# A change to a kernel

A Trainium2 kernel in raw Bass. Each change is traced through the code before it is run; then its result is given, and at the end why.

## The inputs

The reference program's inputs, by name, type and shape:

~~~text
x: float32 [1250, 512]
src: int32 [20000]
dst: int32 [20000]
L0_gnn_adj_norm_sp: float32 [1]
L0_gnn_W: float32 [512, 512]
L0_gnn_b: float32 [512]
L0_gnn_gamma: float32 [512]
L0_gnn_beta: float32 [512]
L0_ffn_router_w: float32 [512, 16]
L0_ffn_router_b: float32 [16]
L0_ffn_w1: float32 [16, 512, 256]
L0_ffn_b1: float32 [16, 256]
L0_ffn_w2: float32 [16, 256, 512]
L0_ffn_b2: float32 [16, 512]
L1_gnn_W_qkv: float32 [1536, 512]
L1_gnn_b_qkv: float32 [1536]
L1_gnn_W_ff: float32 [512, 512]
L1_gnn_b_ff: float32 [512]
L1_ffn_ln_scale: float32 [512]
L1_ffn_ln_bias: float32 [512]
L1_ffn_shared_in_w: float32 [2048, 512]
L1_ffn_shared_out_w: float32 [512, 1024]
L1_ffn_shared_out_b: float32 [512]
L1_ffn_expert_in_w: float32 [2048, 512]
L1_ffn_expert_out_weight: float32 [8, 512, 1024]
L1_ffn_expert_out_bias: float32 [8, 512]
L1_ffn_group_gate_w: float32 [2, 512]
L1_ffn_expert_gate_w: float32 [8, 512]
L1_ffn_group_bias: float32 [2]
L1_ffn_expert_bias: float32 [8]
~~~

## The kernel

This version passes the check below. Parts that the changes do not touch are left out, as marked.

~~~python
import numpy as np
import concourse.bass as bass
from concourse import mybir
from contextlib import ExitStack
F32 = mybir.dt.float32
BF16 = mybir.dt.bfloat16
F16 = mybir.dt.float16
U16 = mybir.dt.uint16
I32 = mybir.dt.int32
ALU = mybir.AluOpType
ACT = mybir.ActivationFunctionType
AX = mybir.AxisListType
N = 1250
D = 512
E = 20000
TP = 125
NT = N // TP
ET = E // TP
DC = D // 128
SPANS = [(0, 500), (500, 500), (1000, 250)]
# ... lines 21 to 23 left out
R1, H1 = 16, 256
TOP1 = 4
HEADS, DK = 8, 64
H2 = 1024
G2, EG2 = 2, 4
R2 = G2 * EG2
TOP2 = 2
class OnChip:
    pass
def blocks5(ap):
    return ap.rearrange("p (a b) -> p a b", b=256)[:, :, 0:250]
def five(ap):
    return ap.rearrange("p (a b) -> p a b", b=250)
def adjacency_stage(nc, k, d):
# ... lines 38 to 44 stand in the diff
        edges_f = sb("edges_f", [HALF, 2, 2, TP], F32)
        bounds_q = sb("bounds_q", [HALF, 2, 2], F32)
        spread = sb("spread", [HALF, 2, 2, HALF], F32)
        src_e = sb("src_e", [TP, ET], F32)
        dst_e = sb("dst_e", [TP, ET], F32)
# ... lines 50 to 57 left out
        before = sb("before", [NT, NT], F32)
# ... lines 59 to 62 left out
        RING = 4
# ... lines 64 to 82 left out
        table_done = sem("table_done")
# ... lines 84 to 88 left out
        turned = sem("turned")
        turned_copied = sem("turned_copied")
        with nc.Block() as block:
# ... lines 92 to 103 left out
            def _(pool):
# ... lines 105 to 114 left out
                pool.affine_select(out=k.IDENT[:, :], in_=k.IDENT[:, :], compare_op=ALU.not_equal, fill=1.0,
                                   base=0, pattern=[[-1, 128]], channel_multiplier=1).then_inc(ident_done, 1)
                pool.affine_select(out=before[:, :], in_=before[:, :], compare_op=ALU.is_gt, fill=0.0,
                                   base=0, pattern=[[1, NT]], channel_multiplier=-1).then_inc(ident_done, 1)
# ... lines 119 to 263 left out
def normalise_rows_vector(nc, k, dve, src, dst, s, done):
# ... lines 265 to 272 left out
    for t in range(NT):
        nc.vector.tensor_scalar(dst[:, t, :], src[:, t, :], k.MV[:, t, 0:1], k.RSTD[:, t:t + 1],
                                ALU.subtract, ALU.mult).then_inc(done, 1)
# ... lines 276 to 278 left out
def turn_rows_tensor(nc, k, pe, banks, rows_done, turned, taken):
    for t in range(NT):
        pe.wait_ge(rows_done, t + 1)
        if t >= len(banks):
            pe.wait_ge(taken, t - len(banks) + 1)
        for c in range(DC):
            last = nc.tensor.transpose(banks[t % len(banks)][:, c * TP:(c + 1) * TP],
                                       k.XN[:, t, c * 128:(c + 1) * 128], k.IDENT[0:TP, 0:TP])
        last.then_inc(turned, 1)
def turn_rows_scalar(nc, k, act, banks, turned, taken):
    for t in range(NT):
        act.wait_ge(turned, t + 1)
        nc.scalar.activation(k.XT[:, :, t * TP:(t + 1) * TP],
                             banks[t % len(banks)][:, 0:DC * TP].rearrange("p (c n) -> p c n", n=TP),
                             ACT.Copy).then_inc(taken, 1)
def norm_semaphores(sem, name):
    s = OnChip()
    s.stats, s.moments, s.std, s.rstd = sem(name + "_stats"), sem(name + "_moments"), sem(name + "_std"), sem(name + "_rstd")
    return s
# ... lines 298 to 304 stand in the diff
        column_var = pb("column_var", [128, 512], F32)
        SQ = ctx.enter_context(nc.sbuf_tensor("SQ", [TP, 2, D], F32))
        GAIN = ctx.enter_context(nc.sbuf_tensor("GAIN", [TP, D], F32))
        MEAN = ctx.enter_context(nc.sbuf_tensor("MEAN", [TP, D], F32))
        norm = norm_semaphores(sem, "g")
        rows_done, agg_mm, agg_taken = sem("g_rows_done"), sem("agg_mm"), sem("agg_taken")
# ... lines 311 to 314 left out
        with nc.Block() as block:
            @block.vector
            def _(dve):
# ... lines 318 to 320 left out
                dve.wait_ge(agg_taken, 3 * DC)
                for t in range(NT):
                    dve.wait_ge(z_mm, t + 1)
                    nc.vector.tensor_tensor(Z[:, t, :], bank[t % 6][0:TP, :], k.ROWS[:, 0, :], ALU.add).then_inc(z_done, 1)
                dve.wait_ge(mean_mm, 1)
                nc.vector.tensor_scalar(MEAN[:, :], column_mean[0:TP, :], 1.0 / N, None, ALU.mult).then_inc(mean_done, 1)
# ... lines 327 to 397 left out
                for t in range(NT):
                    pe.wait_ge(squared, t + 1)
                    nc.tensor.matmul(column_var[0:TP, :], k.ONES[0:TP, 0:TP], SQ[:, t % 2, :], start=t == 0,
                                     stop=t == NT - 1).then_inc(var_mm, 1)
GROUP = 256
# ... lines 403 to 411 stand in the diff
        self.RANK = sb("RANK", [TP, NT, experts], F32)
        self.SEL = sb("SEL", [TP, NT, experts], F32)
        self.GATE = sb("GATE", [TP, NT, experts], F32)
        self.SLOT = sb("SLOT", [TP, NT, experts], F32)
        self.PICK = sb("PICK", [TP, top, NT, experts], F32)
        self.WORK = sb("WORK", [TP, top, NT, experts], F32)
        self.PAIR = sb("PAIR", [TP, experts, experts], F32)
        self.OVER = sb("OVER", [TP, experts, 4], F32)
        self.TOTAL = sb("TOTAL", [TP, experts], F32)
        self.TAB = sb("TAB", [TP, 3, experts], F32)
        self.TABI = sb("TABI", [1, 3, experts], I32)
        self.AT = sb("AT", [TP, top, NT], F32)
        self.INDEX = sb("INDEX", [TP, top, NT], I32)
        self.WEIGHT = sb("WEIGHT", [TP, top, NT], F32)
        self.lower_done, self.selected, self.counted = sem("lower_done"), sem("selected"), sem("counted")
        self.step, self.table_done, self.index_done = sem("step"), sem("table_done"), sem("index_done")
    def gpsimd(self, nc, pool):
        pool.memset(self.LOWER[:, :, :], 1.0).then_inc(self.lower_done, 1)
        pool.memset(self.EARLIER[:, :], 1.0).then_inc(self.lower_done, 1)
        pool.wait_ge(self.lower_done, 2)
        pool.affine_select(out=self.LOWER[:, :, :], in_=self.LOWER[:, :, :], compare_op=ALU.is_gt, fill=0.0, base=0,
                           pattern=[[1, self.R], [-1, self.R]], channel_multiplier=0).then_inc(self.lower_done, 1)
        pool.affine_select(out=self.EARLIER[:, :], in_=self.EARLIER[:, :], compare_op=ALU.is_gt, fill=0.0, base=0,
                           pattern=[[1, TP]], channel_multiplier=-1).then_inc(self.lower_done, 1)
    def tensor(self, nc, pe, k, places, totals):
        R = self.R
        pe.wait_ge(self.lower_done, 4)
        pe.wait_ge(self.selected, 1)
        flat = self.SEL[:, :, :].rearrange("p t e -> p (t e)")
        nc.tensor.matmul(places[0:TP, 0:NT * R], self.EARLIER[:, :], flat, start=True, stop=False)
        for s in range(1, NT):
            nc.tensor.matmul(places[0:TP, s * R:NT * R], k.ONES[0:TP, 0:TP], flat[:, 0:(NT - s) * R], start=False, stop=s == NT - 1)
        for t in range(NT):
            last = nc.tensor.matmul(totals[0:TP, 0:R], k.ONES[0:TP, 0:TP], self.SEL[:, t, :], start=t == 0, stop=t == NT - 1)
        last.then_inc(self.counted, 1)
    def vector(self, nc, dve, places, totals):
        R, K = self.R, self.K
        n = [0]
        def chain(instruction):
            n[0] += 1
            instruction.then_inc(self.step, 1)
            dve.wait_ge(self.step, n[0])
# ... lines 454 to 467 left out
        nc.vector.tensor_copy(self.TABI[:, :, :], self.TAB[0:1, :, :]).then_inc(self.table_done, 1)
# ... lines 469 to 475 left out
        nc.vector.tensor_copy(self.INDEX[:, :, :], self.AT[:, :, :]).then_inc(self.index_done, 1)
# ... lines 477 to 479 left out
    def row(self, engine, e):
        return engine.value_load(self.TABI[0:1, 0, bass.ds(e, 1)], min_val=0, max_val=N * self.K)
    def groups(self, engine, e):
        return engine.value_load(self.TABI[0:1, 1, bass.ds(e, 1)], min_val=1, max_val=(N + GROUP - 1) // GROUP)
    def base(self, engine, e):
        return engine.value_load(self.TABI[0:1, 2, bass.ds(e, 1)], min_val=0, max_val=groups_max(self.R, self.K) - 1)
def mixture_stage(nc, k, d):
# ... lines 487 to 493 stand in the diff
    rows_in = nc.dram_tensor("m_rows_in", (N * TOP1 + 5 * GROUP, D), F32, kind="Internal").ap()
    rows_out = nc.dram_tensor("m_rows_out", (N * TOP1 + 5 * GROUP, D), F32, kind="Internal").ap()
    with ctx:
        W1 = [sb(f"W1_{p}", [128, DC, H1], F32) for p in range(2)]
        W2 = [sb(f"W2_{p}", [128, HC, D], F32) for p in range(2)]
        B1 = [sb(f"B1_{p}", [128, HC], F32) for p in range(2)]
        SLOTS = sb("SLOTS", [128, SB, D], F32)
        SLOTST = sb("SLOTST", [128, DC, GROUP], F32)
        HID = sb("HID", [128, HC, GROUP], F32)
        OUT = sb("OUT", [128, SB, D], F32)
        RES = sb("RES", [TP, BACK, D], F32)
        ZERO = sb("ZERO", [128, D], F32)
        B2 = sb("B2", [R1, D], F32)
        RW = sb("RW", [128, DC, R1], F32)
        RB = sb("RB", [TP, R1], F32)
        LG = sb("LG", [TP, NT, R1], F32)
# ... lines 510 to 516 stand in the diff
        rows_done, turned, taken = sem("m_rows_done"), sem("m_turned"), sem("m_taken")
        w_ready = [sem(f"w_ready{p}") for p in range(2)]
        small_in, logit_mm, zero_done, pad_in = sem("small_in"), sem("logit_mm"), sem("zero_done"), sem("pad_in")
        vstep, shifted, exped, gates = sem("m_vstep"), sem("shifted"), sem("exped"), sem("gates")
        gates_turned, gates_copied, bias_mm, bias_added = sem("gates_turned"), sem("gates_copied"), sem("bias_mm"), sem("bias_added")
        sent, slots_in = sem("m_sent"), sem("slots_in")
        slots_turned, slots_copied, hid_mm, hid_done = sem("slots_turned"), sem("slots_copied"), sem("hid_mm"), sem("hid_done")
        y_mm, y_copied, out_stored, pool_passed = sem("y_mm"), sem("y_copied"), sem("out_stored"), sem("m_pool_passed")
        passed = sem("m_passed")
        back_in = [sem(f"back_in{i}") for i in range(BACK)]
        back_added = sem("back_added")
        w1v = d["w1"].rearrange("e (c p) h -> e p c h", p=128)
        w2v = d["w2"].rearrange("e (c p) f -> e p c f", p=128)
        with nc.Block() as block:
            @block.sync
            def _(sp):
                sp.dma_start(RW[:, :, :], d["router_w"].rearrange("(c p) e -> p c e", p=128)).then_inc(small_in, 16)
                sp.dma_start(RB[:, :], d["router_b"].rearrange("(a n) -> a n", a=1).to_broadcast([TP, R1])).then_inc(small_in, 16)
                sp.dma_start(B2[:, :], d["b2"]).then_inc(small_in, 16)
                sp.wait_ge(zero_done, 1)
                for s in range(SB):
                    sp.dma_start(rows_in[N * TOP1 + 128 * s:N * TOP1 + 128 * (s + 1), :], ZERO[:, :]).then_inc(pad_in, 16)
# ... lines 539 to 541 left out
                with sp.Fori(0, R1) as e:
                    row, groups, base = D1.row(sp, e), D1.groups(sp, e), D1.base(sp, e)
# ... lines 544 to 546 left out
                last_base, last_groups = D1.base(sp, R1 - 1), D1.groups(sp, R1 - 1)
# ... lines 548 to 552 left out
            def _(pool):
# ... lines 554 to 567 left out
                with pool.Fori(1, R1 // 2) as u:
                    for p in range(2):
                        done = D1.base(pool, 2 * u + p - 1)
# ... lines 571 to 573 left out
                last_base, last_groups = D1.base(pool, R1 - 1), D1.groups(pool, R1 - 1)
# ... lines 575 to 583 left out
            def _(dve):
# ... lines 585 to 590 left out
                mine = LG[:, :, :].unsqueeze(3).to_broadcast([TP, NT, R1, R1])
                other = LG[:, :, :].unsqueeze(2).to_broadcast([TP, NT, R1, R1])
                beat = BEAT[:, 0, :, :].rearrange("p t (i j) -> p t i j", j=R1)
# ... lines 594 to 642 left out
            def _(act):
# ... lines 644 to 651 left out
                def copy_slots(g):
                    act.wait_ge(slots_turned, g + 2)
                    for s in range(SB):
                        nc.scalar.activation(SLOTST[:, :, s * 128:(s + 1) * 128], tbank[s][:, :].rearrange("p (c n) -> p c n", n=128),
                                             ACT.Copy).then_inc(slots_copied, 1)
                act.sem_inc(out_stored, 16)
                copy_slots(0)
                with act.Fori(0, R1 // 2) as u:
                    for p in range(2):
                        row, groups, base = D1.row(act, 2 * u + p), D1.groups(act, 2 * u + p), D1.base(act, 2 * u + p)
# ... lines 662 to 671 left out
            def _(pe):
# ... lines 673 to 695 left out
                def turn_slots(g):
                    pe.wait_ge(slots_in, 16 * g + 16)
                    for s in range(SB):
                        for c in range(DC):
                            last = nc.tensor.transpose(tbank[s][:, c * 128:(c + 1) * 128], SLOTS[:, s, c * 128:(c + 1) * 128], k.IDENT[:, :])
                    last.then_inc(slots_turned, 1)
                turn_slots(0)
                with pe.Fori(0, R1 // 2) as u:
                    for p in range(2):
                        groups, base = D1.groups(pe, 2 * u + p), D1.base(pe, 2 * u + p)
                        with pe.Fori(base, base + groups) as g:
                            pe.wait_ge(w_ready[p], 48 * u + 48)
                            pe.wait_ge(slots_copied, SB * g + SB)
# ... lines 709 to 714 left out
                            pe.wait_ge(hid_done, HC * g + HC)
                            for s in range(SB):
                                pe.wait_ge(y_copied, SB * g + s + 1)
                                for h in range(HC):
                                    last = nc.tensor.matmul(ybank[s][:, :], HID[:, h, s * 128:(s + 1) * 128], W2[p][:, h, :],
                                                            start=h == 0, stop=h == HC - 1)
                                last.then_inc(y_mm, 1)
def attention_stage(nc, k, d):
# ... lines 723 to 729 stand in the diff
    with ctx:
        WQKV = sb("WQKV", [128, 3, DC, 128], F32)
        WFF = sb("WFF", [128, D], F32)
        BQK = sb("BQK", [128, 2], F32)
# ... lines 734 to 750 left out
        rows_done, turned, taken = sem("a_rows_done"), sem("a_turned"), sem("a_taken")
# ... lines 752 to 758 left out
        bank = lambda i: score[:, 512 * i:512 * (i + 1)] if i < 3 else turn[:, i - 3, :]
        turn_banks = [bank(i) for i in range(6)]
        with nc.Block() as block:
# ... lines 762 to 856 left out
            def _(pe):
# ... lines 858 to 861 left out
                with pe.Fori(0, PAIRS) as i:
# ... lines 863 to 919 left out
                    for t in range(NT):
# ... lines 921 to 923 left out
                            pe.wait_ge(ff_added, NT * i + t - 2 + 3)
                        nc.tensor.matmul(bank(t % 3)[0:TP, :], MSGT[:, t * TP:(t + 1) * TP], WFF[:, :], start=True, stop=True).then_inc(ff_mm, 1)
                pe.wait_ge(ff_added, NT * PAIRS + 3)
def feedforward_stage(nc, k, d):
# ... lines 928 to 966 stand in the diff
            @block.sync
            def _(sp):
                for j, row in enumerate((d["ln_scale"], d["ln_bias"], d["shared_out_b"])):
                    sp.dma_start(ROW[:, j, :], row.rearrange("(a n) -> a n", a=1).to_broadcast([TP, D])).then_inc(small_in, 16)
# ... lines 971 to 1002 stand in the diff
                dve.wait_ge(rows1, NT)
                normalise_rows_vector(nc, k, dve, k.XN, k.XN, norm2, rows2)
                dve.wait_ge(small_in, 96)
                for t in range(NT):
                    dve.wait_ge(rows2, t + 1)
                    nc.vector.tensor_tensor(k.XN[:, t, :], k.XN[:, t, :], ROW[:, 0, :], ALU.mult).then_inc(scaled_rows, 1)
                for t in range(NT):
                    dve.wait_ge(scaled_rows, t + 1)
                    nc.vector.tensor_tensor(k.XN[:, t, :], k.XN[:, t, :], ROW[:, 1, :], ALU.add).then_inc(rows_done, 1)
                n = [0]
                def chain(instruction):
                    n[0] += 1
                    instruction.then_inc(vs, 1)
                    dve.wait_ge(vs, n[0])
                dve.wait_ge(logit_mm, 1)
# ... lines 1018 to 1024 left out
                chain(nc.vector.tensor_tensor(P4[:, 2, :, :], P4[:, 0, :, :], P4[:, 1, :, :], ALU.add))
                chain(nc.vector.tensor_reduce(COL[:, 0, :], P4[:, 2, :, :], AX.X, ALU.max))
                chain(nc.vector.tensor_tensor(P4[:, 0, :, :], P4[:, 2, :, :], COL[:, 0, :].unsqueeze(2).to_broadcast([TP, NT, EG2]), ALU.subtract))
                dve.wait_ge(exped, 1)
                chain(nc.vector.tensor_reduce(COL[:, 0, :], P4[:, 1, :, :], AX.X, ALU.add))
# ... lines 1030 to 1047 stand in the diff
                chain(nc.vector.tensor_scalar(COL[:, 1, :], COL[:, 0, :], 1e-8, None, ALU.add))
# ... lines 1049 to 1105 stand in the diff
                    for c in range(DC):
# ... lines 1107 to 1159 stand in the diff
        def _(sp):
            sp.dma_start(d["out"].rearrange("(t p) c -> p t c", p=TP), k.X[:, :, :]).then_inc(stored, 16)
            sp.wait_ge(stored, 16)
def program(nc, d):
    with ExitStack() as ctx:
        sb = lambda n, s, t: ctx.enter_context(nc.sbuf_tensor(n, s, t))
        k = OnChip()
        k.X = sb("X", [TP, NT, D], F32)
        k.XN = sb("XN", [TP, NT, D], F32)
        k.XT = sb("XT", [128, DC, N], F32)
        k.IDENT = sb("IDENT", [128, 128], F32)
# ... lines 1171 to 1176 left out
        k.x_in = ctx.enter_context(nc.semaphore("x_in"))
        k.gnn_w_in = ctx.enter_context(nc.semaphore("gnn_w_in"))
        stop = d.get("stop", 4)
        with ExitStack() as graph:
            k.A16 = graph.enter_context(nc.sbuf_tensor("A16", [TP, NT, N], U16))
            k.M = graph.enter_context(nc.sbuf_tensor("M", [TP, NT, N], BF16))
            with ExitStack() as gnn:
# ... lines 1184 to 1191 stand in the diff
            if stop == 2:
                return finish_stage(nc, k, d)
            attention_stage(nc, k, d)
            if stop == 3:
                return finish_stage(nc, k, d)
# ... lines 1197 to 1235 left out
~~~

## The check

Each version is built for the chip and then run in the instruction-level simulator with its race detector on. The run must end, and the outputs must be finite and agree with the reference within bounds. A version can fail by a data race, a semaphore race, a deadlock, NaN or inf, wrong values, a read of memory that it has not written, or a refusal by the build. The simulator fills memory that was never written with NaN and refuses most reads of bytes that still belong to an earlier tile.

## Change 1, to the kernel above

~~~diff
--- before.py
+++ after.py
@@ -38,7 +38,7 @@
     ctx = ExitStack()
     sb = lambda n, s, t: ctx.enter_context(nc.sbuf_tensor(n, s, t))
     pb = lambda n, s, t: ctx.enter_context(nc.psum_tensor(n, s, t))
-    sem = lambda n: ctx.enter_context(nc.semaphore(n))
+    sem = lambda n: nc.alloc_semaphore(name=n)
     HALF = ET // 2
     with ctx:
         edges_i = sb("edges_i", [HALF, 2, 2, TP], I32)
@@ -298,7 +298,7 @@
 def graph_stage(nc, k, d):
     ctx = ExitStack()
     pb = lambda n, s, t: ctx.enter_context(nc.psum_tensor(n, s, t))
-    sem = lambda n: ctx.enter_context(nc.semaphore(n))
+    sem = lambda n: nc.alloc_semaphore(name=n)
     with ctx:
         bank = [pb(f"gbank{i}", [128, 512], F32) for i in range(6)]
         column_mean = pb("column_mean", [128, 512], F32)
@@ -403,9 +403,9 @@
 def groups_max(experts, top):
     return N * top // GROUP + experts
 class Dispatch:
-    def __init__(self, nc, ctx, name, experts, top):
+    def __init__(self, nc, k, ctx, name, experts, top):
         sb = lambda n, s, t: ctx.enter_context(nc.sbuf_tensor(name + n, s, t))
-        sem = lambda n: ctx.enter_context(nc.semaphore(name + n))
+        sem = lambda n: nc.alloc_semaphore(name=name + n)
         self.R, self.K = experts, top
         self.LOWER = sb("LOWER", [TP, experts, experts], F32)
         self.EARLIER = sb("EARLIER", [TP, TP], F32)
@@ -487,7 +487,7 @@
     ctx = ExitStack()
     sb = lambda n, s, t: ctx.enter_context(nc.sbuf_tensor(n, s, t))
     pb = lambda n, s, t: ctx.enter_context(nc.psum_tensor(n, s, t))
-    sem = lambda n: ctx.enter_context(nc.semaphore(n))
+    sem = lambda n: nc.alloc_semaphore(name=n)
     HC = H1 // 128
     SB = GROUP // 128
     BACK = 8
@@ -510,7 +510,7 @@
         GT = sb("GT", [R1, N], F32)
         COL = sb("COL", [TP, 3, NT], F32)
         BEAT = sb("BEAT", [TP, 2, NT, R1 * R1], F32)
-        D1 = Dispatch(nc, ctx, "m_", R1, TOP1)
+        D1 = Dispatch(nc, k, ctx, "m_", R1, TOP1)
         bank = [pb(f"mbank{i}", [128, 512], F32) for i in range(8)]
         ybank, tbank, hbank = bank[0:4], bank[4:6], bank[6:8]
         norm = norm_semaphores(sem, "m")
@@ -723,7 +723,7 @@
     ctx = ExitStack()
     sb = lambda n, s, t: ctx.enter_context(nc.sbuf_tensor(n, s, t))
     pb = lambda n, s, t: ctx.enter_context(nc.psum_tensor(n, s, t))
-    sem = lambda n: ctx.enter_context(nc.semaphore(n))
+    sem = lambda n: nc.alloc_semaphore(name=n)
     PAIRS = HEADS // 2
     UNITS = 2 * NT
     SCALE = 1.0 / float(np.sqrt(DK))
@@ -928,39 +928,57 @@
     ctx = ExitStack()
     sb = lambda n, s, t: ctx.enter_context(nc.sbuf_tensor(n, s, t))
     pb = lambda n, s, t: ctx.enter_context(nc.psum_tensor(n, s, t))
-    sem = lambda n: ctx.enter_context(nc.semaphore(n))
+    sem = lambda n: nc.alloc_semaphore(name=n)
     HC = H2 // 128
+    HALF = H2 // 512
     GE = G2 + R2
+    SB = GROUP // 128
+    BACK = 8
+    RING = 3
+    rows_in = nc.dram_tensor("f_rows_in", (N * TOP2 + 5 * GROUP, H2), F32, kind="Internal").ap()
+    rows_out = nc.dram_tensor("f_rows_out", (N * TOP2 + 5 * GROUP, D), F32, kind="Internal").ap()
     with ctx:
         WIN = [sb(f"WIN{p}", [128, 2, DC, 128], F32) for p in range(2)]
         WOUT = [sb(f"WOUT{p}", [128, HC, D], F32) for p in range(2)]
         HID = sb("HID2", [128, HC, N], F32)
-        SILU = [sb(f"SILU{p}", [128, 500], F32) for p in range(2)]
+        HIDN = sb("HIDN", [TP, RING, H2], F32)
+        SILU = [sb(f"SILU{p}", [128, 512], F32) for p in range(2)]
+        LATE = sb("LATE", [128, 9216], F32)
+        WEX = LATE[:, 0:2 * H2 * DC].rearrange("p (c f) -> p c f", c=DC)
+        SLOTS = LATE[:, 0:SB * H2].rearrange("p (s f) -> p s f", s=SB)
+        SLOTST = LATE[:, 2048:2048 + HC * GROUP].rearrange("p (c n) -> p c n", c=HC)
+        OUT = LATE[:, 4096:4096 + SB * D].rearrange("p (s f) -> p s f", s=SB)
+        RES = LATE[0:TP, 5120:5120 + BACK * D].rearrange("p (b f) -> p b f", b=BACK)
         ROW = sb("ROW2", [TP, 3, D], F32)
         GW = sb("GW", [128, DC, GE], F32)
         GB = sb("GB", [TP, GE], F32)
         EB = sb("EB", [R2, D], F32)
         LG = sb("LG2", [TP, NT, GE], F32)
-        BEST = sb("BEST", [TP, 3, NT], F32)
+        BEST = sb("BEST", [TP, 2, NT], F32)
         P4 = sb("P4", [TP, 4, NT, EG2], F32)
         COL = sb("COL2", [TP, 3, NT], F32)
         RANK = sb("RANK2", [TP, NT, EG2], F32)
         BEAT = sb("BEAT2", [TP, 2, NT, EG2 * EG2], F32)
         LOWER = sb("LOWER2", [TP, EG2, EG2], F32)
-        GATE = sb("GATE2", [TP, NT, R2], F32)
-        CNT = sb("CNT", [TP, NT, R2], F32)
-        CT = sb("CT", [R2, N], F32)
+        CT = k.XN[0:R2, :, :].rearrange("p t c -> p (t c)")[:, 0:N]
+        D2 = Dispatch(nc, k, ctx, "f_", R2, TOP2)
         bank = [pb(f"fbank{i}", [128, 512], F32) for i in range(8)]
         norm, norm2 = norm_semaphores(sem, "f"), norm_semaphores(sem, "f2")
         rows1, rows2, scaled_rows, rows_done = sem("f_rows1"), sem("f_rows2"), sem("f_scaled"), sem("f_rows_done")
         turned, taken = sem("f_turned"), sem("f_taken")
-        small_in, lower_done, lower_half, logit_mm = sem("f_small_in"), sem("f_lower"), sem("f_lower_half"), sem("f_logit_mm")
+        small_in, lower_done, compared, logit_mm, zero_done, pad_in = sem("f_small_in"), sem("f_lower"), sem("f_compared"), sem("f_logit_mm"), sem("f_zero"), sem("f_pad_in")
         win_in = [sem(f"win_in{p}") for p in range(2)]
         wout_in = [sem(f"wout_in{p}") for p in range(2)]
-        vs, exped, gates, shared_bias = sem("f_vs"), sem("f_exped"), sem("f_gates"), sem("shared_bias")
+        wex_in = sem("wex_in")
+        vs, exped, shared_bias = sem("f_vs"), sem("f_exped"), sem("shared_bias")
         cnt_turned, cnt_copied, cb_mm, cb_added = sem("cnt_turned"), sem("cnt_copied"), sem("cb_mm"), sem("cb_added")
-        in_mm, silu_done, hid_done, y_mm, y_added = sem("in_mm"), sem("silu_done"), sem("f_hid_done"), sem("f_y_mm"), sem("f_y_added")
-        stored = sem("stored")
+        ex_mm, ex_silu, ex_done, sent = sem("ex_mm"), sem("ex_silu"), sem("ex_done"), sem("f_sent")
+        in_mm, silu_done, hid_done, shared_mm, shared_added = sem("in_mm"), sem("silu_done"), sem("f_hid_done"), sem("shared_mm"), sem("shared_added")
+        slots_in = [sem(f"f_slots_in{s}") for s in range(SB)]
+        slots_turned, slots_copied = [sem(f"f_slots_turned{s}") for s in range(SB)], [sem(f"f_slots_copied{s}") for s in range(SB)]
+        y_mm, y_copied, out_stored, passed = sem("f_y_mm"), sem("f_y_copied"), sem("f_out_stored"), sem("f_passed")
+        back_in = [sem(f"f_back_in{i}") for i in range(BACK)]
+        back_added, stored = sem("f_back_added"), sem("stored")
         winv = d["in_w"].rearrange("w (c p) (s j q) -> w j p s c q", p=128, s=2, q=128)
         woutv = d["out_w"].rearrange("e (j p) f -> e p j f", p=128)
         with nc.Block() as block:
@@ -971,32 +989,73 @@
                 sp.dma_start(GW[:, :, :], d["gate_w"].rearrange("(c p) e -> p c e", p=128)).then_inc(small_in, 16)
                 sp.dma_start(GB[:, :], d["gate_b"].rearrange("(a n) -> a n", a=1).to_broadcast([TP, GE])).then_inc(small_in, 16)
                 sp.dma_start(EB[:, :], d["expert_out_b"]).then_inc(small_in, 16)
+                for c in range(DC):
+                    sp.dma_start(WEX[:, c, :], d["in_w"][1, 128 * c:128 * (c + 1), :]).then_inc(wex_in, 16)
+                sp.wait_ge(zero_done, 1)
+                for s in range(SB):
+                    sp.dma_start(rows_in[N * TOP2 + 128 * s:N * TOP2 + 128 * (s + 1), :], HID[:, 0, 0:H2]).then_inc(pad_in, 16)
                 sp.dma_start(WOUT[0][:, :, :], woutv[0]).then_inc(wout_in[0], 16)
-                for part in range(2):
-                    for j in range(HC):
-                        n, p = HC * part + j, j % 2
-                        if n >= 2:
-                            sp.wait_ge(in_mm, 6 * (n - 1))
-                        for s in range(2):
-                            sp.dma_start(WIN[p][:, s, :, :], winv[part, j, :, s]).then_inc(win_in[p], 16)
-                with sp.Fori(0, R2 // 2) as u:
-                    for p in range(2):
-                        sp.wait_ge(y_mm, NT * (2 * u + p + 1))
-                        sp.dma_start(WOUT[1 - p][:, :, :], woutv[bass.ds(2 * u + p + 1, 1)].rearrange("o p j f -> p (o j) f")).then_inc(wout_in[1 - p], 16)
-                for t in range(NT):
-                    sp.wait_ge(y_added, NT * R2 + t + 1 + 4)
+                sp.dma_start(WOUT[1][:, :, :], woutv[1]).then_inc(wout_in[1], 16)
+                for j in range(HC):
+                    if j >= 2:
+                        sp.wait_ge(in_mm, 6 * (j - 1))
+                    for s in range(2):
+                        sp.dma_start(WIN[j % 2][:, s, :, :], winv[0, j, :, s]).then_inc(win_in[j % 2], 16)
+                sp.wait_ge(pad_in, 16 * SB)
+                sp.wait_ge(D2.table_done, 1)
+                sp.wait_ge(sent, 16 * TOP2 * NT)
+                sp.wait_ge(ex_mm, 2 * HALF * NT)
+                with sp.Fori(0, R2) as e:
+                    row, groups, base = D2.row(sp, e), D2.groups(sp, e), D2.base(sp, e)
+                    with sp.Fori(0, groups) as j:
+                        for s in range(SB):
+                            sp.wait_ge(slots_turned[s], base + j + 1)
+                            sp.dma_start(SLOTS[:, s, :], rows_in[bass.ds(row + GROUP * j + 128 * s, 128), :]).then_inc(slots_in[s], 16)
+                last_base, last_groups = D2.base(sp, R2 - 1), D2.groups(sp, R2 - 1)
+                for s in range(SB):
+                    sp.wait_ge(slots_turned[s], last_base + last_groups + 1)
+                    sp.dma_start(SLOTS[:, s, :], rows_in[0:128, :]).then_inc(slots_in[s], 16)
+                sp.wait_ge(slots_turned[SB - 1], last_base + last_groups + 2)
+                sp.sem_inc(passed, 1)
+                for t in range(NT):
+                    sp.wait_ge(back_added, TOP2 * (t + 1))
                     sp.dma_start(d["out"][t * TP:(t + 1) * TP, :], k.X[:, t, :]).then_inc(stored, 16)
                 sp.wait_ge(stored, 16 * NT)
             @block.gpsimd
             def _(pool):
+                pool.memset(HID[:, 0, 0:H2], 0.0).then_inc(zero_done, 1)
                 pool.memset(LOWER[:, :, :], 1.0).then_inc(lower_done, 1)
                 pool.wait_ge(lower_done, 1)
                 pool.affine_select(out=LOWER[:, :, :], in_=LOWER[:, :, :], compare_op=ALU.is_gt, fill=0.0, base=0,
                                    pattern=[[1, EG2], [-1, EG2]], channel_multiplier=0).then_inc(lower_done, 1)
+                D2.gpsimd(nc, pool)
                 pool.wait_ge(small_in, 96)
                 pool.wait_ge(rows1, NT)
                 for t in range(NT):
                     pool.tensor_tensor(k.X[:, t, :], k.X[:, t, :], ROW[:, 2, :], ALU.add).then_inc(shared_bias, 1)
+                pool.wait_ge(D2.index_done, 1)
+                for t in range(NT):
+                    pool.wait_ge(ex_done, HALF * (t + 1))
+                    for r in range(TOP2):
+                        pool.indirect_dma_start(rows_in[0:N * TOP2, :], bass.IndirectOffsetOnAxis(D2.INDEX[:, r, t:t + 1], 0),
+                                                HIDN[:, t % RING, :], None).then_inc(sent, 16)
+                pool.wait_ge(shared_mm, NT)
+                pool.dma_start(WOUT[0][:, :, :], woutv[2]).then_inc(wout_in[0], 16)
+                with pool.Fori(1, R2 // 2) as u:
+                    for p in range(2):
+                        done = D2.base(pool, 2 * u + p - 1)
+                        pool.wait_ge(y_mm, SB * done + SB)
+                        pool.sem_inc(passed, 1)
+                        pool.dma_start(WOUT[1 - p][:, :, :], woutv[bass.ds(2 * u + p + 1, 1)].rearrange("o p j f -> p (o j) f")).then_inc(wout_in[1 - p], 16)
+                last_base, last_groups = D2.base(pool, R2 - 1), D2.groups(pool, R2 - 1)
+                pool.wait_ge(out_stored, 16 * (last_base + last_groups) + 16)
+                pool.sem_inc(passed, 1)
+                for n in range(NT * TOP2):
+                    t, r = divmod(n, TOP2)
+                    if n >= BACK:
+                        pool.wait_ge(back_added, n - BACK + 1)
+                    pool.indirect_dma_start(RES[:, n % BACK, :], None, rows_out[0:N * TOP2, :],
+                                            bass.IndirectOffsetOnAxis(D2.INDEX[:, r, t:t + 1], 0)).then_inc(back_in[n % BACK], 16)
             @block.vector
             def _(dve):
                 normalise_rows_vector(nc, k, dve, k.X, k.XN, norm, rows1)
@@ -1030,18 +1089,20 @@
                 chain(nc.vector.reciprocal(COL[:, 1, :], COL[:, 0, :]))
                 chain(nc.vector.tensor_tensor(P4[:, 2, :, :], P4[:, 1, :, :], COL[:, 1, :].unsqueeze(2).to_broadcast([TP, NT, EG2]), ALU.mult))
                 dve.wait_ge(lower_done, 2)
-                for t in range(NT):
-                    mine = P4[:, 2, t, :].unsqueeze(2).to_broadcast([TP, EG2, EG2])
-                    other = P4[:, 2, t, :].unsqueeze(1).to_broadcast([TP, EG2, EG2])
-                    beat = BEAT[:, 0, t, :].rearrange("p (i j) -> p i j", j=EG2)
-                    same = BEAT[:, 1, t, :].rearrange("p (i j) -> p i j", j=EG2)
-                    nc.vector.tensor_tensor(beat, other, mine, ALU.is_gt).then_inc(lower_half, 1)
-                    nc.vector.tensor_tensor(same, other, mine, ALU.is_equal).then_inc(lower_half, 1)
-                dve.wait_ge(lower_half, 2 * NT)
+                mine = P4[:, 2, :, :].unsqueeze(3).to_broadcast([TP, NT, EG2, EG2])
+                other = P4[:, 2, :, :].unsqueeze(2).to_broadcast([TP, NT, EG2, EG2])
+                nc.vector.tensor_tensor(BEAT[:, 0, :, :].rearrange("p t (i j) -> p t i j", j=EG2), other, mine, ALU.is_gt).then_inc(compared, 1)
+                nc.vector.tensor_tensor(BEAT[:, 1, :, :].rearrange("p t (i j) -> p t i j", j=EG2), other, mine, ALU.is_equal).then_inc(compared, 1)
+                dve.wait_ge(compared, 2)
                 chain(nc.vector.tensor_tensor(BEAT[:, 1, :, :], BEAT[:, 1, :, :],
                                               LOWER[:, :, :].rearrange("p i j -> p (i j)").unsqueeze(1).to_broadcast([TP, NT, EG2 * EG2]), ALU.mult))
                 chain(nc.vector.tensor_tensor(BEAT[:, 0, :, :], BEAT[:, 0, :, :], BEAT[:, 1, :, :], ALU.add))
                 chain(nc.vector.tensor_reduce(RANK[:, :, :], BEAT[:, 0, :, :].rearrange("p t (i j) -> p t i j", j=EG2), AX.X, ALU.add))
+                chain(nc.vector.tensor_scalar(COL[:, 0:2, :], BEST[:, :, :], float(-EG2), float(EG2), ALU.mult, ALU.add))
+                for g in range(2):
+                    chain(nc.vector.tensor_tensor(D2.RANK[:, :, EG2 * g:EG2 * (g + 1)], RANK[:, :, :],
+                                                  COL[:, g, :].unsqueeze(2).to_broadcast([TP, NT, EG2]), ALU.add))
+                nc.vector.tensor_scalar(D2.SEL[:, :, :], D2.RANK[:, :, :], TOP2 - 0.5, None, ALU.is_lt).then_inc(D2.selected, 1)
                 chain(nc.vector.tensor_scalar(RANK[:, :, :], RANK[:, :, :], TOP2 - 0.5, None, ALU.is_lt))
                 chain(nc.vector.tensor_tensor(P4[:, 0, :, :], P4[:, 2, :, :], RANK[:, :, :], ALU.mult))
                 chain(nc.vector.tensor_reduce(COL[:, 0, :], P4[:, 0, :, :], AX.X, ALU.add))
@@ -1049,57 +1110,91 @@
                 chain(nc.vector.reciprocal(COL[:, 2, :], COL[:, 1, :]))
                 chain(nc.vector.tensor_tensor(P4[:, 3, :, :], P4[:, 0, :, :], COL[:, 2, :].unsqueeze(2).to_broadcast([TP, NT, EG2]), ALU.mult))
                 for g in range(2):
-                    best = BEST[:, g, :].unsqueeze(2).to_broadcast([TP, NT, EG2])
-                    nc.vector.tensor_tensor(GATE[:, :, EG2 * g:EG2 * (g + 1)], P4[:, 3, :, :], best, ALU.mult).then_inc(gates, 1)
-                    nc.vector.tensor_tensor(CNT[:, :, EG2 * g:EG2 * (g + 1)], RANK[:, :, :], best, ALU.mult).then_inc(gates, 1)
+                    chain(nc.vector.tensor_tensor(D2.GATE[:, :, EG2 * g:EG2 * (g + 1)], P4[:, 3, :, :],
+                                                  BEST[:, g, :].unsqueeze(2).to_broadcast([TP, NT, EG2]), ALU.mult))
+                def expert_rows(t):
+                    if t >= RING:
+                        dve.wait_ge(sent, 16 * TOP2 * (t - RING + 1))
+                    for h in range(HALF):
+                        m = HALF * t + h
+                        dve.wait_ge(ex_silu, m + 1)
+                        dve.wait_ge(ex_mm, 2 * m + 2)
+                        nc.vector.tensor_tensor(HIDN[:, t % RING, 512 * h:512 * (h + 1)], SILU[m % 2][0:TP, :], bank[2 * (m % 3) + 1][0:TP, :],
+                                                ALU.mult).then_inc(ex_done, 1)
+                expert_rows(0)
+                D2.vector(nc, dve, bank[6], bank[7])
+                for t in range(1, NT):
+                    expert_rows(t)
+                m = 0
+                for j in range(HC):
+                    for c0, w in SPANS:
+                        dve.wait_ge(silu_done, m + 1)
+                        dve.wait_ge(in_mm, 2 * m + 2)
+                        nc.vector.tensor_tensor(HID[:, j, c0:c0 + w], SILU[m % 2][:, 0:w], bank[2 * (m % 2) + 1][:, 0:w], ALU.mult).then_inc(hid_done, 1)
+                        m += 1
                 dve.wait_ge(shared_bias, NT)
                 for t in range(NT):
-                    dve.wait_ge(cb_mm, t + 1)
-                    nc.vector.tensor_tensor(k.X[:, t, :], k.X[:, t, :], bank[4 + t % 4][0:TP, :], ALU.add).then_inc(cb_added, 1)
-                dve.wait_ge(cb_added, NT)
-                dve.wait_ge(gates, 4)
-                dve.sem_inc(y_added, 4)
-                def hidden(part):
-                    m = 3 * HC * part
-                    for j in range(HC):
-                        for c0, w in SPANS:
-                            dve.wait_ge(silu_done, m + 1)
-                            nc.vector.tensor_tensor(HID[:, j, c0:c0 + w], SILU[m % 2][:, 0:w], bank[2 * (m % 2) + 1][:, 0:w], ALU.mult).then_inc(hid_done, 1)
-                            m += 1
-                hidden(0)
-                for t in range(NT):
-                    dve.wait_ge(y_mm, NT + t + 1)
-                    nc.vector.tensor_tensor(k.X[:, t, :], k.X[:, t, :], bank[4 + t % 4][0:TP, :], ALU.add).then_inc(y_added, 1)
-                dve.wait_ge(y_added, NT + 4)
-                hidden(1)
-                with dve.Fori(0, R2 // 2) as u:
-                    for m in range(2 * NT):
-                        p, t = divmod(m, NT)
-                        dve.wait_ge(y_mm, 2 * NT * (u + 1) + m + 1)
-                        dve.wait_ge(y_added, NT + 2 * NT * u + m + 4)
-                        nc.vector.scalar_tensor_tensor(out=k.X[:, t, :], in0=bank[4 + (m + 2) % 4][0:TP, :],
-                                                       scalar=GATE[:, t, bass.ds(2 * u + p, 1)], in1=k.X[:, t, :],
-                                                       op0=ALU.mult, op1=ALU.add).then_inc(y_added, 1)
+                    dve.wait_ge(shared_mm, t + 1)
+                    nc.vector.tensor_tensor(k.X[:, t, :], k.X[:, t, :], bank[4 + t % 4][0:TP, :], ALU.add).then_inc(shared_added, 1)
+                dve.sem_inc(y_copied, SB)
+                with dve.Fori(0, R2) as e:
+                    groups, base = D2.groups(dve, e), D2.base(dve, e)
+                    with dve.Fori(base, base + groups) as g:
+                        dve.wait_ge(out_stored, 16 * g + 16)
+                        for s in range(SB):
+                            dve.wait_ge(y_mm, SB * g + SB + s + 1)
+                            nc.vector.tensor_copy(OUT[:, s, :], bank[4 + s][:, :]).then_inc(y_copied, 1)
+                dve.wait_ge(shared_added, NT)
+                for n in range(NT * TOP2):
+                    t, r = divmod(n, TOP2)
+                    dve.wait_ge(back_in[n % BACK], 16 * (n // BACK + 1))
+                    if n:
+                        dve.wait_ge(back_added, n)
+                    nc.vector.scalar_tensor_tensor(out=k.X[:, t, :], in0=RES[:, n % BACK, :], scalar=D2.WEIGHT[:, r, t:t + 1],
+                                                   in1=k.X[:, t, :], op0=ALU.mult, op1=ALU.add).then_inc(back_added, 1)
             @block.scalar
             def _(act):
                 normalise_rows_scalar(nc, k, act, norm)
                 normalise_rows_scalar(nc, k, act, norm2)
-                turn_rows_scalar(nc, k, act, bank[4:8], turned, taken)
+                turn_rows_scalar(nc, k, act, bank[0:4], turned, taken)
                 act.wait_ge(vs, 8)
                 nc.scalar.activation(P4[:, 1, :, :], P4[:, 0, :, :], ACT.Exp).then_inc(exped, 1)
+                for m in range(HALF * NT):
+                    act.wait_ge(ex_mm, 2 * m + 1)
+                    if m >= 2:
+                        act.wait_ge(ex_done, m - 1)
+                    nc.scalar.activation(SILU[m % 2][0:TP, :], bank[2 * (m % 3)][0:TP, :], ACT.Silu).then_inc(ex_silu, 1)
+                for m in range(3 * HC):
+                    w = SPANS[m % 3][1]
+                    act.wait_ge(in_mm, 2 * m + 1)
+                    if m >= 2:
+                        act.wait_ge(hid_done, m - 1)
+                    else:
+                        act.wait_ge(ex_done, HALF * NT)
+                    nc.scalar.activation(SILU[m % 2][:, 0:w], bank[2 * (m % 2)][:, 0:w], ACT.Silu).then_inc(silu_done, 1)
                 for g, (t0, n) in enumerate(GROUPS):
                     act.wait_ge(cnt_turned, g + 1)
-                    nc.scalar.activation(CT[:, t0 * TP:(t0 + n) * TP], bank[1 + g][0:R2, 0:n * TP], ACT.Copy).then_inc(cnt_copied, 1)
-                for m in range(2 * 3 * HC):
-                    w = SPANS[m % 3][1]
-                    act.wait_ge(in_mm, 2 * m + 2)
-                    if m >= 2:
-                        act.wait_ge(hid_done, m - 1)
-                    nc.scalar.activation(SILU[m % 2][:, 0:w], bank[2 * (m % 2)][:, 0:w], ACT.Silu).then_inc(silu_done, 1)
+                    nc.scalar.activation(CT[:, t0 * TP:(t0 + n) * TP], bank[g][0:R2, 0:n * TP], ACT.Copy).then_inc(cnt_copied, 1)
+                def copy_slots(g, s):
+                    act.wait_ge(slots_turned[s], g + 2)
+                    for q in range(2):
+                        last = nc.scalar.activation(SLOTST[:, 4 * q:4 * q + 4, s * 128:(s + 1) * 128],
+                                                    bank[2 * s + q][:, :].rearrange("p (c n) -> p c n", n=128), ACT.Copy)
+                    last.then_inc(slots_copied[s], 1)
+                act.sem_inc(out_stored, 16)
+                for s in range(SB):
+                    copy_slots(0, s)
+                with act.Fori(0, R2) as e:
+                    row, groups, base = D2.row(act, e), D2.groups(act, e), D2.base(act, e)
+                    with act.Fori(0, groups) as j:
+                        g = base + j
+                        for s in range(SB):
+                            copy_slots(g + 1, s)
+                        act.wait_ge(y_copied, SB * g + 2 * SB)
+                        act.dma_start(rows_out[bass.ds(row + GROUP * j, GROUP), :].rearrange("(s p) c -> p s c", p=128), OUT[:, :, :]).then_inc(out_stored, 16)
             @block.tensor
             def _(pe):
-                pe.sem_inc(y_mm, NT)
-                turn_rows_tensor(nc, k, pe, bank[4:8], rows_done, turned, taken)
+                turn_rows_tensor(nc, k, pe, bank[0:4], rows_done, turned, taken)
                 pe.wait_ge(taken, NT)
                 pe.wait_ge(small_in, 96)
                 for t in range(NT):
@@ -1107,53 +1202,72 @@
                         last = nc.tensor.matmul(bank[6][0:TP, t * GE:(t + 1) * GE], k.XT[:, c, t * TP:(t + 1) * TP], GW[:, c, :],
                                                 start=c == 0, stop=c == DC - 1)
                 last.then_inc(logit_mm, 1)
-                pe.wait_ge(gates, 4)
+                pe.wait_ge(wex_in, 16 * DC)
+                for t in range(NT):
+                    if t == 1:
+                        D2.tensor(nc, pe, k, bank[6], bank[7])
+                    for h in range(HALF):
+                        m = HALF * t + h
+                        if m >= 3:
+                            pe.wait_ge(ex_done, m - 2)
+                        for s in range(2):
+                            for c in range(DC):
+                                last = nc.tensor.matmul(bank[2 * (m % 3) + s][0:TP, :], k.XT[:, c, t * TP:(t + 1) * TP],
+                                                        WEX[:, c, H2 * s + 512 * h:H2 * s + 512 * (h + 1)], start=c == 0, stop=c == DC - 1)
+                            last.then_inc(ex_mm, 1)
+                pe.wait_ge(ex_done, HALF * NT)
+                pe.wait_ge(zero_done, 1)
+                m = 0
+                for j in range(HC):
+                    pe.wait_ge(win_in[j % 2], 32 * (j // 2 + 1))
+                    for c0, w in SPANS:
+                        if m >= 2:
+                            pe.wait_ge(hid_done, m - 1)
+                        for s in range(2):
+                            for c in range(DC):
+                                last = nc.tensor.matmul(bank[2 * (m % 2) + s][:, 0:w], WIN[j % 2][:, s, c, :], k.XT[:, c, c0:c0 + w],
+                                                        start=c == 0, stop=c == DC - 1)
+                            last.then_inc(in_mm, 1)
+                        m += 1
+                pe.wait_ge(wout_in[0], 16)
+                pe.wait_ge(hid_done, 3 * HC)
                 for g, (t0, n) in enumerate(GROUPS):
                     for t in range(n):
-                        last = nc.tensor.transpose(bank[1 + g][0:R2, t * TP:(t + 1) * TP], CNT[:, t0 + t, :], k.IDENT[0:TP, 0:TP])
+                        last = nc.tensor.transpose(bank[g][0:R2, t * TP:(t + 1) * TP], D2.SEL[:, t0 + t, :], k.IDENT[0:TP, 0:TP])
                     last.then_inc(cnt_turned, 1)
                 pe.wait_ge(cnt_copied, 3)
                 for t in range(NT):
                     if t >= 4:
-                        pe.wait_ge(cb_added, t - 3)
-                    nc.tensor.matmul(bank[4 + t % 4][0:TP, :], CT[:, t * TP:(t + 1) * TP], EB[:, :], start=True, stop=True).then_inc(cb_mm, 1)
-                pe.wait_ge(cb_added, NT)
-                def hidden(part):
-                    m = 3 * HC * part
+                        pe.wait_ge(shared_added, t - 3)
                     for j in range(HC):
-                        n = HC * part + j
-                        pe.wait_ge(win_in[j % 2], 32 * (n // 2 + 1))
-                        for c0, w in SPANS:
-                            if m >= 2:
-                                pe.wait_ge(hid_done, m - 1)
-                            for s in range(2):
-                                for c in range(DC):
-                                    last = nc.tensor.matmul(bank[2 * (m % 2) + s][:, 0:w], WIN[j % 2][:, s, c, :], k.XT[:, c, c0:c0 + w],
-                                                            start=c == 0, stop=c == DC - 1)
-                                last.then_inc(in_mm, 1)
-                            m += 1
-                hidden(0)
-                pe.wait_ge(wout_in[0], 16)
-                pe.wait_ge(hid_done, 3 * HC)
-                for t in range(NT):
-                    if t >= 4:
-                        pe.wait_ge(y_added, t - 3 + 4)
-                    for j in range(HC):
-                        last = nc.tensor.matmul(bank[4 + t % 4][0:TP, :], HID[:, j, t * TP:(t + 1) * TP], WOUT[0][:, j, :],
-                                                start=j == 0, stop=j == HC - 1)
-                    last.then_inc(y_mm, 1)
-                hidden(1)
-                pe.wait_ge(hid_done, 2 * 3 * HC)
+                        nc.tensor.matmul(bank[4 + t % 4][0:TP, :], HID[:, j, t * TP:(t + 1) * TP], WOUT[0][:, j, :], start=j == 0, stop=False)
+                    nc.tensor.matmul(bank[4 + t % 4][0:TP, :], CT[:, t * TP:(t + 1) * TP], EB[:, :], start=False, stop=True).then_inc(shared_mm, 1)
+                for s in range(SB):
+                    pe.sem_inc(slots_turned[s], 1)
+                pe.sem_inc(y_mm, SB)
+                pe.wait_ge(shared_added, NT)
+                pe.wait_ge(D2.table_done, 1)
+                def turn_slots(g, s):
+                    pe.wait_ge(slots_in[s], 16 * g + 16)
+                    for c in range(HC):
+                        last = nc.tensor.transpose(bank[2 * s + c // 4][:, (c % 4) * 128:(c % 4 + 1) * 128], SLOTS[:, s, c * 128:(c + 1) * 128],
+                                                   k.IDENT[:, :])
+                    last.then_inc(slots_turned[s], 1)
+                for s in range(SB):
+                    turn_slots(0, s)
                 with pe.Fori(0, R2 // 2) as u:
-                    for m in range(2 * NT):
-                        p, t = divmod(m, NT)
-                        if t == 0:
-                            pe.wait_ge(wout_in[1 - p], 16 * u + 16 + (16 if p == 1 else 0))
-                        pe.wait_ge(y_added, NT + 2 * NT * u + m + 1)
-                        for j in range(HC):
-                            last = nc.tensor.matmul(bank[4 + (m + 2) % 4][0:TP, :], HID[:, j, t * TP:(t + 1) * TP], WOUT[1 - p][:, j, :],
-                                                    start=j == 0, stop=j == HC - 1)
-                        last.then_inc(y_mm, 1)
+                    for p in range(2):
+                        groups, base = D2.groups(pe, 2 * u + p), D2.base(pe, 2 * u + p)
+                        with pe.Fori(base, base + groups) as g:
+                            pe.wait_ge(wout_in[1 - p], 16 * u + 16 * (p + 1))
+                            for s in range(SB):
+                                pe.wait_ge(slots_copied[s], g + 1)
+                                pe.wait_ge(y_copied, SB * g + s + 1)
+                                for j in range(HC):
+                                    last = nc.tensor.matmul(bank[4 + s][:, :], SLOTST[:, j, s * 128:(s + 1) * 128], WOUT[1 - p][:, j, :],
+                                                            start=j == 0, stop=j == HC - 1)
+                                last.then_inc(y_mm, 1)
+                                turn_slots(g + 1, s)
 def finish_stage(nc, k, d):
     with nc.semaphore("stored") as stored, nc.Block() as block:
         @block.sync
@@ -1184,8 +1298,11 @@
                 k.AT = gnn.enter_context(nc.sbuf_tensor("AT", [TP, NT, N], F32))
                 k.WT = gnn.enter_context(nc.sbuf_tensor("WT", [128, DC, D], F32))
                 k.ROWS = gnn.enter_context(nc.sbuf_tensor("ROWS", [TP, 3, D], F32))
+                before = nc.snapshot_sems()
                 adjacency_stage(nc, k, d)
                 graph_stage(nc, k, d)
+                nc.clear_and_free_semaphores(nc.allocated_since(before))
+                nc.all_engine_barrier()
             if stop == 1:
                 return finish_stage(nc, k, d)
             mixture_stage(nc, k, d)
~~~

### Trace

1. Hunks in order.
- Adjacency, graph, mixture, attention and feedforward: `sem` becomes `nc.alloc_semaphore`. `Dispatch` gains a `k` argument.
- Feedforward allocations: new `rows_in`/`rows_out`, `HIDN` [125, 3, 1024], and `LATE` [128, 9216] carrying WEX, SLOTS, SLOTST, OUT and RES. CT moves into `k.XN`, BEST drops to 2 rows, and D2 is new, with many new semaphores.
- sync: WEX loads, pad stores from HID, both WOUT loads, WIN for part 0 only, slot loads, final stores.
- gpsimd: HID zeroing, scatter of HIDN on `sent`, WOUT loads, gathers into RES.
- vector: combined ranks, `expert_rows`, shared part, OUT copies, weighted adds.
- scalar: SiLU for both parts, CT copies, slot copies, row stores.
- tensor: expert input matmuls in banks 0-5, D2 in banks 6-7, shared part, slots.
- Program: a snapshot before the graph stages, then a clear and a barrier after them.

2. Does the clear after the graph stages hit a live semaphore? `x_in` and `gnn_w_in` are allocated before `before = nc.snapshot_sems()`, so they are outside the set. The clear follows the stages' Blocks and precedes `nc.all_engine_barrier()`. How a Block ends is not printed, so nothing is concluded against it. Mixture and attention no longer free theirs; the feedforward list comes to roughly 90, and the full total cannot be formed.

3. SBUF space in bytes. X 20480, XN 20480, XT 20000 and IDENT 512 give 61472. WIN 8192, WOUT 32768, HID 40000, HIDN 12288, SILU 4096, LATE 36864 and ROW 6144 add 140352, giving 201824. GW 160, GB 40, EB 2048, LG 400, BEST 80, P4 640, COL 120, RANK 160, BEAT 1280 and LOWER 64 add 4992: 206816. D2 adds 256+500+1280+640+640+256+128+32+96+96+80+80+80 = 4164: 210980. The usable limit is about 208 KiB, about 212,800, leaving about 1,800 for lines 1171-1176, which are left out. A further 512 for ONES and a few hundred for statistics would fit. Tight, but no refusal is shown.

4. LATE overlaps. WEX is 0:8192, SLOTS 0:2048, SLOTST 2048:4096, OUT 4096:5120, RES 5120:9216. SLOTS is loaded after `sp.wait_ge(ex_mm, 2 * HALF * NT)` = 40, when every WEX read is complete. SLOTST, OUT and RES are written only behind slots that depend on that load. CT in XN is written after `cnt_turned`, long after the XN transposes. These close.

5. Ranks: COL = -4*BEST+4 gives 0 for the chosen group and 4 for the other, and SEL keeps ranks below 1.5. The chained adds order the reads. `BEST[:, 2]` might be used in lines 1018-1024, which are left out.

6. Expert banks: m=0,1,2 use banks 0/1, 2/3, 4/5. At m=3 the tensor engine waits `ex_done` 1; at m=19 it waits 17. At t=1 `D2.tensor` waits `selected`, which the vector engine issues before `expert_rows(0)`, and that needs only `ex_mm` 4 from t=0. `D2.vector` then produces `index_done`, needed by the scatters before `expert_rows(3)`. No cycle.

7. HIDN ring of 3: who guards the slot reuse? The producer waits `dve.wait_ge(sent, 16 * TOP2 * (t - RING + 1))`: 32 at t=3, 64 at t=4, 224 at t=9. The scatters read `HIDN[:, t % RING, :]` and all increment the one `sent`. Before t=0's two scatters land, can others be in flight? The Pool waits only `ex_done` 2, 4, 6 for t=0, 1, 2. The vector engine reaches 6 without waiting on `sent`, so six scatters (96 increments) may be outstanding when it waits for 32.

8. Does same-queue issue make 32 mean t=0? The Trainium skill's page on DMA says a DMA's 16 increments come from engines that finish independently, and that with two DMAs in flight on one semaphore a partial count can be filled by the later one. An engine that has finished three scatters offsets one that has finished one. So 32 can be met by t=1 increments while a t=0 scatter still reads HIDN slot 0, which `expert_rows(3)` then overwrites. No other wait separates them. The wait can be met by different sets of increments. The same holds at t=4 (64, with t=1, 2, 3 outstanding) and at t=9.

9. The other partial waits, for contrast. `win_in[j % 2]` waits for both halves, and the next reuse is behind `in_mm`. `slots_in[s]` has one load in flight per s. `out_stored` has one store in flight, since OUT is not rewritten before it. `back_in[n % BACK]` is per slot. `small_in` 96, `wex_in` 64 and `pad_in` 32 are full totals. Only `sent` inside the ring lacks this.

10. Pad stores: sync reads `HID[:, 0, 0:H2]` after `zero_done`. The vector engine writes `HID[:, 0, 0:500]` after `in_mm` 2, and no wait on `pad_in` precedes that; sync waits `pad_in` only after the WIN loop. A link exists through the WIN loads, issued later on the same queue: on one queue of one engine a later completed descriptor implies that earlier ones have finished reading, and both transfers span 128 partitions. On the chip that covers the reads; a detector that honours only semaphores would call it a data race. It lies later in time than step 8.

11. Expert tail. For u=0, p=0 uses WOUT[1] at count 16 (index 1 of `out_w`), and p=1 uses WOUT[0] at 32 (index 2, loaded after `shared_mm` 10). At u=3 the last load is index 8. Slot turns: first the count 1, then 2 after turn 0, and the scalar engine waits g+2. SLOTST for g+1 is written after a turn issued behind the y matmuls, and bank reuse waits `slots_copied[s]` g+1. Rows reach at most 2500+255, inside the padded 2756. All closed.

12. Weighing: the `sent` wait at t=3 comes first and is structural, visible whatever the timing if increments from several scatters are counted as unordered. The HID pad read is second, as a data race. Both would vanish if the detector takes one queue's transfers as completing in order. The forecast is a semaphore race on `sent`, with a data race next.

Verdict before the run: it fails with a semaphore race (chance of passing: 24 in 100).

### Result

The version failed with a semaphore race.

~~~text
SemaphoreRace: DVE (I-5040) waits for semaphore $220 f_sent >= 32, which can be met by Pool (I-4561) (incremented it to 16), Pool (I-4564) (incremented it to 32) and also by Pool (I-4575) (incremented it to 80), Pool (I-4578) (incremented it to 96): on hardware the wait may pass after either.
~~~

## Trying a fix

Steps 7 and 8 found this fault. DVE I-5040 is the `f_sent >= 32` wait at t=3. Pool I-4561 and I-4564 are t=0's scatters; I-4575 and I-4578, reaching 80 and 96, are t=2's. Each HIDN ring slot needs its own semaphore.

~~~diff
--- before.py
+++ after.py
@@ -973,5 +973,6 @@
         vs, exped, shared_bias = sem("f_vs"), sem("f_exped"), sem("shared_bias")
         cnt_turned, cnt_copied, cb_mm, cb_added = sem("cnt_turned"), sem("cnt_copied"), sem("cb_mm"), sem("cb_added")
-        ex_mm, ex_silu, ex_done, sent = sem("ex_mm"), sem("ex_silu"), sem("ex_done"), sem("f_sent")
+        ex_mm, ex_silu, ex_done = sem("ex_mm"), sem("ex_silu"), sem("ex_done")
+        sent = [sem(f"f_sent{i}") for i in range(RING)]
         in_mm, silu_done, hid_done, shared_mm, shared_added = sem("in_mm"), sem("silu_done"), sem("f_hid_done"), sem("shared_mm"), sem("shared_added")
         slots_in = [sem(f"f_slots_in{s}") for s in range(SB)]
@@ -1004,5 +1005,6 @@
                 sp.wait_ge(pad_in, 16 * SB)
                 sp.wait_ge(D2.table_done, 1)
-                sp.wait_ge(sent, 16 * TOP2 * NT)
+                for i in range(RING):
+                    sp.wait_ge(sent[i], 16 * TOP2 * len(range(i, NT, RING)))
                 sp.wait_ge(ex_mm, 2 * HALF * NT)
                 with sp.Fori(0, R2) as e:
@@ -1039,5 +1041,5 @@
                     for r in range(TOP2):
                         pool.indirect_dma_start(rows_in[0:N * TOP2, :], bass.IndirectOffsetOnAxis(D2.INDEX[:, r, t:t + 1], 0),
-                                                HIDN[:, t % RING, :], None).then_inc(sent, 16)
+                                                HIDN[:, t % RING, :], None).then_inc(sent[t % RING], 16)
                 pool.wait_ge(shared_mm, NT)
                 pool.dma_start(WOUT[0][:, :, :], woutv[2]).then_inc(wout_in[0], 16)
@@ -1115,5 +1117,5 @@
                 def expert_rows(t):
                     if t >= RING:
-                        dve.wait_ge(sent, 16 * TOP2 * (t - RING + 1))
+                        dve.wait_ge(sent[t % RING], 16 * TOP2 * (t // RING))
                     for h in range(HALF):
                         m = HALF * t + h
@@ -1126,4 +1128,5 @@
                 for t in range(1, NT):
                     expert_rows(t)
+                dve.wait_ge(pad_in, 16 * SB)
                 m = 0
                 for j in range(HC):
~~~

A slot's next scatters follow `ex_done`, hence the vector engine's wait, so 32, 64 and 96 each mean every scatter issued on that slot. The sync totals become 128, 96 and 96. The added `pad_in` wait at 32 orders step 10's HID reads before the overwrite and cannot cycle. Two more semaphores are needed; the message numbers `f_sent` 220, and 25 allocations follow it, which should fit in 256. A hidden later fault remains the main risk. Chance of passing: 82 in 100.

The patched version stopped with an error in the simulator.

~~~text
RuntimeError: Attempt to update semaphore #207 wout_in0 in software dma but it must start at 0 and instead its value is 16
~~~

### A second try, on top of the first

The first fault is gone: the run got past the `f_sent` waits, and this message shows another fault that it had hidden. `wout_in0` is `wout_in[0]`. Sync issues `sp.dma_start(WOUT[0][:, :, :], woutv[0])`, a hardware-generated DMA, and brings it to 16. After `shared_mm` the Pool issues `pool.dma_start(WOUT[0][:, :, :], woutv[2])` on the same semaphore, a software DMA that wants it at 0 at its first use. `wout_in[1]` has the same slip: sync loads index 1, the Pool loop index 3. The change split the WOUT loads between issuers. The Trainium skill's DMA page asks for a dedicated semaphore that is 0 at first DMA use. Moving sync's two loads to the Pool gives each semaphore one kind of issuer and keeps every count.

~~~diff
--- before.py
+++ after.py
@@ -996,6 +996,4 @@
                 for s in range(SB):
                     sp.dma_start(rows_in[N * TOP2 + 128 * s:N * TOP2 + 128 * (s + 1), :], HID[:, 0, 0:H2]).then_inc(pad_in, 16)
-                sp.dma_start(WOUT[0][:, :, :], woutv[0]).then_inc(wout_in[0], 16)
-                sp.dma_start(WOUT[1][:, :, :], woutv[1]).then_inc(wout_in[1], 16)
                 for j in range(HC):
                     if j >= 2:
@@ -1027,4 +1025,6 @@
             def _(pool):
                 pool.memset(HID[:, 0, 0:H2], 0.0).then_inc(zero_done, 1)
+                for p in range(2):
+                    pool.dma_start(WOUT[p][:, :, :], woutv[p]).then_inc(wout_in[p], 16)
                 pool.memset(LOWER[:, :, :], 1.0).then_inc(lower_done, 1)
                 pool.wait_ge(lower_done, 1)
~~~

Both semaphores now start at 0 and rise only by Pool DMAs, as the old `f_sent` did to 96 in the first run. The waits for 16 and 32 keep their meaning: the load of index 2 follows `shared_mm`, that of index 3 follows expert 0's `y_mm`. Neither early load waits on anything, so no cycle arises. Slot turns, row stores and gathers have not yet run to the end, and values are unchecked; that is the risk. Chance of passing: 80 in 100.

The patched version passed the check.

The pass confirms the per-slot `sent` semaphores together with the Pool issuing every WOUT load; the patched version was not run on a chip. Both faults are cured at their source, and the scatter path and the ring of 3 stay. Given up are sync's issue of the first two WOUT loads and any overlap of the shared HID writes with unfinished pad stores. The need of the `pad_in` wait is not proven.

## Why change 1 failed

The deciding rule is in the Trainium skill's page on DMA: a transfer's 16 increments come from engines that finish independently, so a later transfer on the same semaphore can fill an earlier one's count. Before the change this stage had no scatters and no HIDN ring.

The second fault rests on the run's own words: a software DMA may update a semaphore only if that semaphore started at 0. Before the change sync issued every WOUT load, so each `wout_in` semaphore had one kind of issuer.

A chip could be harmed by the first fault: slot 0 may be rewritten while a tile 0 scatter still reads it, sending wrong rows to `rows_in` (not run).

The trace in hindsight. The verdict was right, and steps 7 and 8 decided it. The trace missed the second fault: step 11 follows the WOUT counts and ends "All closed", but does not compare who issues the loads on one semaphore. Step 12's "with a data race next" did not come about either; the next message was the semaphore's start value, though the first try had by then added a `pad_in` wait.

Step 2 is false in "roughly 90": the printed feedforward list has 61 semaphores plus 6 in D2, so 67. The SBUF sum of step 3 recounts to 210980, with lines 1171 to 1176 left out, and step 5 left BEST open because lines 1018 to 1024 are left out. The patched version leaves those buffers unchanged and passes, which settles both for the check.

To carry over. When a change makes a DMA read from a ring of buffers, compare each partial wait with all increments that may be outstanding on that semaphore; if transfers from several slots share it, a count meant for the oldest slot can be filled by a later one. When it moves some loads to another issuer, check also that each semaphore which a software DMA updates is still at 0 at the first such update, whatever could have raised it before: here it was a hardware-generated DMA.
